# A change to a kernel

A Trainium2 kernel in raw Bass. Each change is traced through the code before it is run; then its result is given, and at the end why.

## The inputs

The reference program's inputs, by name, type and shape:

~~~text
x: float32 [8, 112, 512]
ctx_2048: float32 [8, 375, 512]
mask_BxS2_ik0: int32 [8, 375]
L0_xattn_ln1_w: float32 [512]
L0_xattn_ln1_b: float32 [512]
L0_xattn_ln2_w: float32 [512]
L0_xattn_ln2_b: float32 [512]
L0_xattn_maa_x: float32 [512]
L0_xattn_maa_w: float32 [512]
L0_xattn_maa_k: float32 [512]
L0_xattn_maa_v: float32 [512]
L0_xattn_maa_r: float32 [512]
L0_xattn_maa_g: float32 [512]
L0_xattn_maa_w1: float32 [512, 160]
L0_xattn_maa_w2: float32 [5, 32, 512]
L0_xattn_time_decay: float32 [512]
L0_xattn_decay_w1: float32 [512, 64]
L0_xattn_decay_w2: float32 [64, 512]
L0_xattn_faaaa: float32 [32, 16, 1]
L0_xattn_Wr: float32 [512, 512]
L0_xattn_Wk: float32 [512, 512]
L0_xattn_Wv: float32 [512, 512]
L0_xattn_Wg: float32 [512, 512]
L0_xattn_Wo: float32 [512, 512]
L0_xattn_gn_w: float32 [512]
L0_xattn_gn_b: float32 [512]
L0_xattn_fmaa_k: float32 [512]
L0_xattn_fmaa_r: float32 [512]
L0_xattn_fWk: float32 [512, 512]
L0_xattn_fWr: float32 [512, 512]
L0_xattn_fWv: float32 [512, 512]
L1_xattn_q_w: float32 [512, 512]
L1_xattn_q_b: float32 [512]
L1_xattn_kv_w: float32 [512, 1024]
L1_xattn_kv_b: float32 [1024]
L1_xattn_out_w: float32 [512, 512]
L1_xattn_out_b: float32 [512]
L1_xattn_postnorm_w: float32 [512]
L1_xattn_mlp_w1: float32 [512, 2048]
L1_xattn_mlp_b1: float32 [2048]
L1_xattn_mlp_w2: float32 [2048, 512]
L1_xattn_mlp_b2: float32 [512]
~~~

## The kernel

This version passes the check below. Parts that the changes do not touch are left out, as marked.

~~~python
from contextlib import ExitStack
import concourse.bass as bass
from concourse import mybir
F32 = mybir.dt.float32
F32R = mybir.dt.float32r
I32 = mybir.dt.int32
ALU = mybir.AluOpType
ACT = mybir.ActivationFunctionType
AX = mybir.AxisListType
P = 128
B, T, C = 8, 112, 512
NT = C // P
# ... lines 13 to 21 left out
FF = 4 * C
NF = FF // P
# ... lines 24 to 38 left out
BIG = ["Wv", "Wk", "Wr", "Wg", "Wo", "fWk", "fWr", "fWv", "kw", "vw", "qw", "ow"]
def build(nc, a, out):
    with ExitStack() as ctx:
# ... lines 42 to 74 left out
        FRONT, RAW, TAIL, ROOM_F, ROOM_S, ROOM_T, ROOM_E = 0, 8192, 16384, 24576, 31520, 40128, 47928
# ... lines 76 to 91 left out
        tail = view("tail", TAIL, [P, 4, NT, C])
        W = {n: front[:, i] for i, n in enumerate(BIG[0:4])}
        W.update({n: tail[:, i] for i, n in enumerate(BIG[4:8])})
        W.update({n: raw_w[:, i] for i, n in enumerate(BIG[8:12])})
# ... lines 96 to 167 left out
        lt_hi = room_t.take("lt_hi", [P, NT, T], F32R)
        w1 = view("w1", TAIL, [P, NF, NT, P])
        w2 = view("w2", FRONT + WORDS, [P, NF, C])
        room = Room(ROOM_F, lt_at)
        h1_hi = room.take("h1_hi", [P, B, NT, T], F32R)
        h1_lo = view("h1_lo", h1_at, [P, B, NT, T], F32R)
        w1_hi = [room.take(f"w1_hi{i}", [P, NT, P], F32R) for i in range(2)]
        w1_lo = [room.take(f"w1_lo{i}", [P, NT, P], F32R) for i in range(2)]
        hid, hid_lo, hid_hi = [], [], []
        for i in range(2):
            if i == 1:
                room = Room(hi1_at, hi1_at + NT * PAD)
            at = room.at
            hid.append(room.take(f"hid{i}", [P, BC * T]))
            hid_lo.append(view(f"hid_lo{i}", at, [P, BC * T], F32R))
        hid_hi = [room.take(f"hid_hi{i}", [P, BC * T], F32R) for i in range(2)]
        b1v = room.take("b1v", [P, NF])
        room = Room(ROOM_E, END)
        w2_hi = [room.take(f"w2_hi{i}", [P, C], F32R) for i in range(2)]
        w2_lo = [room.take(f"w2_lo{i}", [P, C], F32R) for i in range(2)]
        lat_all = room.take("lat_all", [T, BC, C])
        b2_rows = ob_rows
        bank = [ctx.enter_context(nc.psum_tensor(f"bank{i}", [P, 512], F32)) for i in range(8)]
        def tiles(i):
            return bank[i][:, 0:NT * T].rearrange("p (k t) -> p k t", k=NT)
        own_bank, mean_bank, var_bank = bank[5][:, 0:T], bank[5][:, 0:T], bank[4][:, 0:T]
        dec_bank = bank[1][:, 0:T]
        rt = tiles(3)
        decay = bank[6][:, 0:NT * T]
        names = """vec_loaded wv_loaded wg_loaded gnv_loaded wv_turned wg_turned const_loaded s0_loaded wk_loaded
            wr_loaded wlate_loaded raw_loaded ob_loaded
            xf_loaded xt_loaded xn_ready xnT_ready xa_ready
            sx_ready xxx_ready tp_ready t_ready m_ready mix_ready xj_ready pv_ready pk_ready pr_ready pg_ready
            vt_ready ks_ready th_ready gate_ready v_stored vb_loaded0 vb_loaded1 vb_loaded2 vb_loaded3 vb_loaded4 vb_loaded5
            a_ready s0_put s_ready prod_ready yacc_ready d1_ready dt_ready d2_ready w_exp decay_ready
            ruk_ready rkp_ready y1_ready y_ready gmean gcen gsq gvar gsd grstd yn_ready
            ya_ready yg_ready wo_ready x2_ready st2 mv2 ve2 rstd2 x2n_ready xcT_ready xc_ready sxc_ready xk_ready
            kkp_ready rrp_ready kk_relu kk_ready ffn_ready rrt_ready ffg lat_ready latT_ready latc_ready
            lat_stored latc_stored st1 mv1 ve1 rstd1 init_pool init_dve vbo_ready ob_ready
            wsplit_hi wsplit cx_loaded0 cx_loaded1 cx_hi_ready cx_ready kv_ready kv_kept qp_ready qt_ready
            mask_loaded0 mask_loaded1 mask_eq pad_ready s_done masked probs pt_ready pt_kept pvh rinv ri_ready ri_kept
            ao_ready lt_hi_ready lt_ready op_ready lat_back latob_ready x1_ready ve3 rstd3 x1n_ready h1T_ready h1_ready
            w1_loaded w2_loaded b1_loaded b2_loaded lat_back0 lat_back1 lat_back2 lat_back3 latb2_ready hp_ready
            hid_ready mo_ready h1_hi_ready h1_lo_ready w1_hi_ready w1_ready w2_hi_ready w2_ready hid_hi_ready
            hid_split step_done y2_ready out_stored0 out_stored1 out_stored2 out_stored3""".split()
        s = {n: sem(n) for n in names}
        def wait(engine, name, count):
            if count > 0:
                engine.wait_ge(s[name], count)
        def real(*sequences):
            return all(0 <= i < B for i in sequences)
        def kv_bank(b, n):
            return n % 2 if b == 0 else HID_BANK[n % 2]
        block = ctx.enter_context(nc.Block())
        @block.sync
        def _(sp):
            sp.dma_start(x_f[:, :], a["x"][0]).then_inc(s["xf_loaded"], 16)
            sp.dma_start(vec[:], a["vec"]).then_inc(s["vec_loaded"], 16)
            sp.dma_start(shifts[:], a["shifts"]).then_inc(s["vec_loaded"], 16)
            for dst, src in ((maa1, "maa1"), (dec1, "dec1"), (dec2, "dec2")):
                sp.dma_start(dst[:], a[src]).then_inc(s["const_loaded"], 16)
            sp.dma_start(maa2[:, 0, :], a["maa2"][0:P, :]).then_inc(s["const_loaded"], 16)
            sp.dma_start(maa2[0:DM, 1, :], a["maa2"][P:P + DM, :]).then_inc(s["const_loaded"], 16)
            sp.dma_start(staged["Wv"][:, :, :], a["wbig"][:, 0]).then_inc(s["wv_loaded"], 16)
            sp.dma_start(W["Wk"], a["wbig"][:, 1]).then_inc(s["wk_loaded"], 16)
            sp.dma_start(W["Wr"], a["wbig"][:, 2]).then_inc(s["wr_loaded"], 16)
            sp.dma_start(staged["Wg"][:, :, :], a["wbig"][:, 3]).then_inc(s["wg_loaded"], 16)
            sp.dma_start(s0[:], a["s0"]).then_inc(s["s0_loaded"], 16)
            def chunk(b, i):
                c, half, n = i // 2, i % 2, b * NCH + i
                wait(sp, "yacc_ready", (n - NBUF) // 2 + 1)
                src = v_scratch[b, c * P:(c + 1) * P, :].rearrange("(h a) t -> h a t", a=S)
                src = src[:, half * VS:(half + 1) * VS, :].rearrange("h a t -> h (a t)")
                sp.dma_start(scan[n % NBUF][:, :, :].rearrange("p a t -> p (a t)"),
                             src.unsqueeze(1).broadcast_to([HT, S, VS * T])
                             ).then_inc(s[f"vb_loaded{n % NBUF}"], 16)
            def late_weights():
                sp.dma_start(x_t[:, :], a["x"][0]).then_inc(s["xt_loaded"], 16)
                rows_of = a["wbig"][:, 4].rearrange("(h j k) m n -> j m h k n", j=NT, k=NT)
                for j in range(NT):
                    for m in range(NT):
                        p = j * H + m * HT
                        sp.dma_start(W["Wo"][p:p + HT, :, :], rows_of[j, m]).then_inc(s["wlate_loaded"], 16)
                with nc.allow_non_contiguous_dma(reason="two vectors, once"):
                    for i, n in enumerate(("gn_w", "gn_b")):
                        of = a["vec"][:, VECS.index(n)].rearrange("(h j k) m -> j m h k", j=NT, k=NT)
                        for j in range(NT):
# ... lines 255 to 260 stand in the diff
            def output_bias():
                sp.dma_start(ob_rows[:, :], a["out_b"].broadcast_to([T, C])).then_inc(s["ob_loaded"], 16)
            def load_context(b):
                p = b % 2
                if b >= 2:
                    wait(sp, "kv_ready", (b - 1) * NPC)
                    wait(sp, "qp_ready", b - 1)
                elif b == 1:
                    wait(sp, "d2_ready", B)
                    wait(sp, "pg_ready", B)
                    wait(sp, "pad_ready", 2)
                wait(sp, "latc_stored", 16 * (b + 1))
                sp.dma_start(cx[p][:, :, T:NKEY], a["ctxt"][b]).then_inc(s[f"cx_loaded{p}"], 16)
                sp.dma_start(cx[p][:, :, 0:T], latc_scratch[b]).then_inc(s[f"cx_loaded{p}"], 16)
            def load_mask(b):
                if b >= 2:
                    wait(sp, "masked", (b - 1) * NH)
                else:
                    wait(sp, "pad_ready", 4 + b)
                sp.dma_start(mask_i[b % 2][:, :], a["mask"][b:b + 1, :].broadcast_to([T, NCTX])
                             ).then_inc(s[f"mask_loaded{b % 2}"], 16)
            def load_latents(b):
                if b:
                    wait(sp, "h1T_ready", b)
                sp.dma_start(lat_in[:, :], lat_scratch[b]).then_inc(s["lat_back"], 16)
            def period(i):
                before, a_, b, d = i - 2, i - 1, i, i + 1
                if real(before):
                    wait(sp, "lat_ready", before + 1)
                    sp.dma_start(lat_scratch[before], lat[:, :]).then_inc(s["lat_stored"], 16)
                    wait(sp, "latc_ready", before + 1)
                    sp.dma_start(latc_scratch[before], latc[:, :, :]).then_inc(s["latc_stored"], 16)
                if real(d + 1):
                    wait(sp, "xn_ready", d + 1)
                    sp.dma_start(x_f[:, :], a["x"][d + 1]).then_inc(s["xf_loaded"], 16)
                if real(b):
                    chunk(b, 6)
                    chunk(b, 7)
                if real(a_, a_ + 1):
                    wait(sp, "x2_ready", a_ + 1)
                    sp.dma_start(x_t[:, :], a["x"][a_ + 1]).then_inc(s["xt_loaded"], 16)
                if real(d):
                    wait(sp, "vt_ready", d + 1)
                    by_quad = v_scratch[d].rearrange("(h j k) t -> j h k t", j=NT, k=NT)
                    for j in range(NT):
                        sp.dma_start(by_quad[j], vt[j * H:(j + 1) * H, :, 0:T]).then_inc(s["v_stored"], 16)
                    wait(sp, "v_stored", 16 * NT * (d + 1))
                    for n in range(NBUF):
                        chunk(d, n)
# ... lines 310 to 315 stand in the diff
                    attention_weight(i - 1)
                elif i == 1 + NT:
                    output_bias()
                    wait(sp, "pad_ready", 1)
                    load_context(0)
# ... lines 321 to 329 stand in the diff
                if real(b + 2):
                    load_context(b + 2)
                    load_mask(b + 2)
            wait(sp, "kv_ready", B * NPC)
            wait(sp, "qp_ready", B)
            sp.dma_start(w2[:, :, :], a["w2"]).then_inc(s["w2_loaded"], 16)
            load_latents(B - 1)
            sp.dma_start(b1v[:, :], a["b1"]).then_inc(s["b1_loaded"], 16)
            for b in range(BC):
                sp.dma_start(lat_all[:, b, :], lat_scratch[b]).then_inc(s[f"lat_back{b}"], 16)
            wait(sp, "latob_ready", B)
            sp.dma_start(b2_rows[:, :], a["b2"].broadcast_to([T, C])).then_inc(s["b2_loaded"], 16)
            for b in range(B):
                sp.wait_ge(s["y2_ready"], b + 1)
                sp.dma_start(out[b], lat_all[:, b % BC, :]).then_inc(s[f"out_stored{b % BC}"], 16)
                if b < BC:
                    sp.wait_ge(s[f"out_stored{b % BC}"], 16)
                    sp.dma_start(lat_all[:, b % BC, :], lat_scratch[b + BC]).then_inc(s[f"lat_back{b % BC}"], 16)
            for b in range(BC):
                sp.wait_ge(s[f"out_stored{b}"], 16 * B // BC)
        @block.gpsimd
        def _(pool):
            g = nc.gpsimd
            g.memset(ident[:, :], 0.0).then_inc(s["init_pool"], 1)
            g.memset(head_mean[:, :], 0.0).then_inc(s["init_pool"], 1)
            g.memset(place[:, :], 1.0).then_inc(s["init_pool"], 1)
            g.memset(neghalf[:, :], -0.5).then_inc(s["init_pool"], 1)
# ... lines 357 to 405 left out
            def period(i):
                a_, b, d = i - 1, i, i + 1
                if real(d):
                    rstd(1, d)
                if real(b):
                    for n in (2, 3, 4, 5):
                        scan_input(b, n)
                if real(a_):
                    rstd(2, a_)
                if real(d):
                    for j in (MIX_V, MIX_K, MIX_W):
                        mixed(d, j)
                if real(b):
                    scan_input(b, 6)
                    scan_input(b, 7)
                if real(d):
                    mixed(d, MIX_R)
                    mixed(d, MIX_G)
                    scan_input(d, 0)
                    scan_input(d, 1)
            for i in range(-1, B + 1):
                period(i)
# ... lines 428 to 440 left out
        def _(dve):
# ... lines 442 to 540 left out
            def latents(b):
# ... lines 542 to 546 left out
                wait(dve, "lat_stored", b * 16)
                wait(dve, "latT_ready", b)
                v.scalar_tensor_tensor(out=lat[:, :], in0=rr[:, :], scalar=0.5, in1=x2[:, :], op0=ALU.mult,
                                       op1=ALU.add).then_inc(s["lat_ready"], 1)
            def weight_low(n):
# ... lines 552 to 555 left out
                for k in range(NT):
                    i = v.tensor_tensor(w_lo[name][:, k, :], W[name][:, k, :], w_hi[name][:, k, :].bitcast(F32),
# ... lines 558 to 566 left out
            def out_bias():
                dve.wait_ge(s["ob_loaded"], 16)
                dve.wait_ge(s["vbo_ready"], 1)
                v.tensor_tensor(ob_rows[:, :], bank[2][0:T, :], ob_rows[:, :], ALU.add).then_inc(s["ob_ready"], 1)
            def period(i):
# ... lines 572 to 626 left out
                if real(b):
                    scan_chunk(b, 4)
                if real(a_):
                    channel_mix(a_)
                if i == B:
                    weight_low(3)
                    context_low(1)
                if real(b):
                    times_r(b, 4)
                    scan_chunk(b, 5)
                    times_r(b, 5)
                if real(d):
                    mix(d, MIX_R)
                    mix(d, MIX_G)
                if real(b):
                    for n in range(6, NCH):
                        scan_chunk(b, n)
                        times_r(b, n)
                if i == 3:
                    dve.wait_ge(s["wg_turned"], 1)
                    v.memset(cx[0][:, :, NKEY:PAD], 0.0).then_inc(s["pad_ready"], 1)
            dve.wait_ge(s["vec_loaded"], 32)
            dve.wait_ge(s["init_pool"], INIT)
            for i in range(-1, B):
                period(i)
            dve.wait_ge(s["pg_ready"], B)
            dve.wait_ge(s["d2_ready"], B)
# ... lines 654 to 661 stand in the diff
                v.tensor_scalar(mask_b[b % 2][:, T:NKEY], mask_i[b % 2][:, :], 0.0, MASKED, ALU.is_equal, ALU.mult
                                ).then_inc(s["mask_eq"], 1)
            def group_max(b, k, first=0, last=HG):
                if k == 0 and first == 0:
                    dve.wait_ge(s["mask_eq"], b + 1)
                    dve.wait_ge(s["pad_ready"], 5)
                dve.wait_ge(s["s_done"], b * NT + k + 1)
                for r in range(first, last):
                    h = k * HG + r
                    v.memset(waiter[:, h + 2:h + 3], 0.0)
                    v.tensor_tensor_reduce(sm[r], bank[r][0:T, 0:NKEY], mask_b[b % 2][:, :],
                                           -1.0 / DH, 3e38, ALU.add, ALU.min, nmax[:, h:h + 1]
                                           ).then_inc(s["masked"], 1)
            def inverse_sums(b):
                dve.wait_ge(s["probs"], b * NH + NH)
                v.reciprocal(rsum[:, 1, :], rsum[:, 0, :]).then_inc(s["rinv"], 1)
            def attention_output(b):
                dve.wait_ge(s["ri_kept"], b + 1)
                dve.wait_ge(s["pvh"], b * NT + NT)
                v.tensor_tensor(lt[:, :, :], tiles(4), lt[:, :, :], ALU.mult).then_inc(s["ao_ready"], 1)
            def attention_low(b):
                dve.wait_ge(s["lt_hi_ready"], b + 1)
                v.tensor_tensor(lt_lo[:, :, :], lt[:, :, :], lt_hi[:, :, :].bitcast(F32), ALU.subtract
                                ).then_inc(s["lt_ready"], 1)
            def rms_start(b):
                dve.wait_ge(s["op_ready"], b + 1)
                dve.wait_ge(s["latob_ready"], b + 1)
# ... lines 689 to 700 left out
            def w1_low(g, p, f):
                dve.wait_ge(s["w1_hi_ready"], g + 1)
                v.tensor_tensor(w1_lo[p][:, :, :], w1[:, bass.ds(f, 1)].rearrange("p f k n -> p (f k) n"),
                                w1_hi[p][:, :, :].bitcast(F32), ALU.subtract).then_inc(s["w1_ready"], 1)
            def w2_low(g, p, f):
                dve.wait_ge(s["w2_hi_ready"], g + 1)
                v.tensor_tensor(w2_lo[p][:, :], w2[:, bass.ds(f, 1)].rearrange("p f n -> p (f n)"),
                                w2_hi[p][:, :].bitcast(F32), ALU.subtract).then_inc(s["w2_ready"], 1)
            def attention(b):
# ... lines 710 to 720 left out
                else:
                    h1_low(1, 0, 2)
                    h1_low(2, 2, 4)
                    w1_low(0, 0, 0)
# ... lines 725 to 729 left out
                if b == B - 1:
                    w1_low(1, 1, 1)
                group_max(b, 3)
                inverse_sums(b)
            mask(0)
            def split_hidden(g, p):
                dve.wait_ge(s["hid_ready"], g + 1)
                v.tensor_copy(hid_hi[p][:, :], hid[p][:, :]).then_inc(s["hid_hi_ready"], 1)
                dve.wait_ge(s["hid_hi_ready"], g + 1)
                v.tensor_tensor(hid_lo[p][:, :], hid[p][:, :], hid_hi[p][:, :].bitcast(F32), ALU.subtract
                                ).then_inc(s["hid_split"], 1)
            def output_rows(n):
                for b in range(n * BC, (n + 1) * BC):
                    if b % BC < BC - 1:
                        dve.wait_ge(s["mo_ready"], n * (BC - 1) + b % BC + 1)
                    else:
                        dve.wait_ge(s["step_done"], (n + 1) * NF)
                    dve.wait_ge(s["latb2_ready"], b + 1)
                    buf = lat_all[:, b % BC, :]
                    v.tensor_tensor(buf, bank[OUT_BANK[b % BC]][0:T, :], buf, ALU.add).then_inc(s["y2_ready"], 1)
            def step(g, p, last=False):
                split_hidden(g, p)
                if not last:
                    w1_low(g + 2, p, (g + 2) % NF)
                if not last or p == 0:
                    w2_low(g + 1, 1 - p, (g + 1) % NF)
            for b in range(B):
                attention(b)
            w2_low(0, 0, 0)
            split_hidden(0, 0)
            attention_output(B - 1)
# ... lines 761 to 773 stand in the diff
            output_rows(0)
            w1_low(NF + 2, 0, 2)
            w2_low(NF + 1, 1, 1)
            step(NF + 1, 1)
            with dve.Fori(NF // 2 + 1, NF - 1) as i:
                step(dve.snap(2 * i), 0)
                step(dve.snap(2 * i + 1), 1)
            step(2 * NF - 2, 0, last=True)
            step(2 * NF - 1, 1, last=True)
            output_rows(1)
        @block.scalar
        def _(act):
            c_ = nc.scalar
            act.wait_ge(s["vec_loaded"], 32)
            act.wait_ge(s["init_pool"], INIT)
            def turned_weight(n, loaded, done):
                act.wait_ge(s[loaded], 16)
                for k in range(NT):
                    i = c_.copy(W[n][:, k, :].rearrange("p (a j h) -> p a j h", a=NT, j=NT),
                                staged[n][:, k, :].rearrange("p (h j a) -> p a j h", a=NT, j=NT))
                i.then_inc(s[done], 1)
            def columns(dst, src, scale, bias, done):
                for k in range(NT):
                    kw = {"bias": V[bias][:, k:k + 1]}
                    if scale is not None:
                        kw["scale"] = V[scale][:, k:k + 1]
                    i = c_.activation(dst[:, k, :], src[:, k, :], ACT.Identity, **kw)
# ... lines 801 to 870 left out
            def latent_columns(b):
                act.wait_ge(s["latT_ready"], b + 1)
                wait(act, "latc_stored", 16 * b)
                c_.copy(latc[:, :, :], tiles(5)).then_inc(s["latc_ready"], 1)
            def weight_high(n):
                name = ("kw", "vw", "qw", "ow")[n]
                act.wait_ge(s["raw_loaded"], 16 * NT)
                if n == 0:
                    act.wait_ge(s["pg_ready"], B)
                for k in range(NT):
                    i = c_.copy(w_hi[name][:, k, :], W[name][:, k, :])
# ... lines 882 to 893 left out
            def period(i):
# ... lines 895 to 953 left out
            for i in range(-1, B):
                period(i)
# ... lines 956 to 968 left out
                weight_high(3)
                relu_squares(a_)
                kv_keep(0, 7)
                second_gate(a_)
                context_high(1)
                query_columns(0)
                latent_columns(a_)
            last_period()
            def exps(b, k):
                for r in range(HG):
                    h = k * HG + r
                    act.wait_ge(s["masked"], b * NH + h + 1)
                    c_.activation(sm[r], sm[r], ACT.Exp, bias=nmax[:, h:h + 1], scale=-1.0,
                                  accum_out=rsum[:, 0, h:h + 1]).then_inc(s["probs"], 1)
            def keep_turned(b, k):
                if b or k:
                    act.wait_ge(s["pvh"], b * NT + k)
                for r in range(HG):
                    act.wait_ge(s["pt_ready"], b * NH + k * HG + r + 1)
                    c_.copy(pts[0:KT_ROWS, r], tiles(r)[0:KT_ROWS]).then_inc(s["pt_kept"], 1)
            def keep_inverse(b):
                act.wait_ge(s["ri_ready"], b + 1)
                wait(act, "op_ready", b)
                c_.copy(lt[:, :, :], tiles(0)).then_inc(s["ri_kept"], 1)
            def attention_high(b):
                act.wait_ge(s["ao_ready"], b + 1)
                c_.copy(lt_hi[:, :, :], lt[:, :, :]).then_inc(s["lt_hi_ready"], 1)
# ... lines 996 to 1001 stand in the diff
                i.then_inc(s["h1_ready"], 1)
            def h1_high(first, last):
                act.wait_ge(s["h1_ready"], last)
                c_.copy(h1_hi[:, first:last], h1[:, first:last]).then_inc(s["h1_hi_ready"], 1)
            def w1_high(p, f):
                c_.copy(w1_hi[p][:, :, :], w1[:, bass.ds(f, 1)].rearrange("p f k n -> p (f k) n")
                        ).then_inc(s["w1_hi_ready"], 1)
            def w2_high(p, f):
                c_.copy(w2_hi[p][:, :], w2[:, bass.ds(f, 1)].rearrange("p f n -> p (f n)")
                        ).then_inc(s["w2_hi_ready"], 1)
            def attention(b):
                more = real(b + 1)
                if b:
                    attention_high(b - 1)
                exps(b, 0)
                if more:
                    kv_keep(b + 1, 0)
                keep_turned(b, 0)
                if more:
                    kv_keep(b + 1, 1)
                else:
                    act.wait_ge(s["kv_ready"], B * NPC)
                    act.wait_ge(s["qp_ready"], B)
                    act.wait_ge(s["pvh"], (B - 1) * NT)
                    h1_high(0, 2)
                exps(b, 1)
                if more:
                    kv_keep(b + 1, 2)
                else:
                    h1_high(2, 4)
                    act.wait_ge(s["w1_loaded"], 16)
                    w1_high(0, 0)
                keep_turned(b, 1)
                if more:
                    kv_keep(b + 1, 3)
                else:
                    w1_high(1, 1)
                if b:
                    mlp_input(b - 1)
                exps(b, 2)
                if more:
                    kv_keep(b + 1, 4)
                keep_turned(b, 2)
                if more:
# ... lines 1046 to 1051 stand in the diff
                    query_columns(b + 1)
                keep_turned(b, 3)
# ... lines 1054 to 1061 stand in the diff
            def hidden(g, p, first=False):
                act.wait_ge(s["hp_ready"], g + 1)
                if not first:
                    act.wait_ge(s["step_done"], g - 1)
                c_.activation(hid[p][:, :], bank[HID_BANK[p]][:, 0:BC * T], ACT.Gelu_apprx_tanh,
                              bias=b1v[:, bass.ds(g % NF, 1)]).then_inc(s["hid_ready"], 1)
            for b in range(B):
                attention(b)
            attention_high(B - 1)
            w1_high(0, 2)
            w2_high(1, 1)
            def step(g, p, first=False, last=False):
                hidden(g, p, first)
                if not last:
                    w1_high(p, (g + 2) % NF)
                if not last or p == 0:
                    if not first or p == 1:
# ... lines 1079 to 1087 stand in the diff
            step(2 * NF - 1, 1, last=True)
        @block.tensor
        def _(pe):
            t_ = nc.tensor
            def turned(dst, src, done):
                for k in range(NT):
                    i = t_.transpose(tiles(dst)[:, k, :], src[:, k * P:(k + 1) * P], ident[0:T, 0:T])
                i.then_inc(s[done], 1)
            def to_columns(dst, w, x, done):
                for m in range(NT):
                    for k in range(NT):
                        i = t_.matmul(tiles(dst)[:, m, :], w[:, k, m * P:(m + 1) * P], x[:, k, :],
                                      start=k == 0, stop=k == NT - 1)
                i.then_inc(s[done], 1)
            def to_rows(dst, w, x, done):
                for k in range(NT):
                    i = t_.matmul(bank[dst][0:T, :], x[:, k, :], w[:, k, :], start=k == 0, stop=k == NT - 1)
                i.then_inc(s[done], 1)
            def input_turned(d):
                pe.wait_ge(s["xn_ready"], d + 1)
                wait(pe, "mix_ready", d * NMIX)
                turned(2, rows_f, "xnT_ready")
            def adapter_inputs(d):
                if d == 0:
                    pe.wait_ge(s["const_loaded"], 16 * 5)
                pe.wait_ge(s["xxx_ready"], d + 1)
                wait(pe, "w_exp", d)
# ... lines 1115 to 1130 left out
                        r = j % 4 * DM
                        i = t_.matmul(tiles(MIX_BANK[j])[:, m, :], maa2[r:r + DM, j // 4, m * P:(m + 1) * P],
                                      t4[r:r + DM, j // 4, :], start=True, stop=True)
                        if m == NT - 1:
                            i.then_inc(s["m_ready"], 1)
            def value_product(d):
                if d == 0:
                    pe.wait_ge(s["wv_turned"], 1)
                pe.wait_ge(s["xj_ready"], d * NMIX + MIX_V + 1)
                to_columns(0, W["Wv"], xj[:, MIX_V % 3], "pv_ready")
            def key_product(d):
                if d == 0:
                    pe.wait_ge(s["wk_loaded"], 16)
                pe.wait_ge(s["xj_ready"], d * NMIX + MIX_K + 1)
                to_columns(2, W["Wk"], xj[:, MIX_K % 3], "pk_ready")
            def decay_in(d):
                pe.wait_ge(s["xj_ready"], d * NMIX + MIX_W + 1)
                for k in range(NT):
                    i = t_.matmul(dec_bank[0:DD, :], dec1[:, k, :], xj[:, MIX_W % 3, k, :],
                                  start=k == 0, stop=k == NT - 1)
                i.then_inc(s["d1_ready"], 1)
            def decay_out(d):
                if d == 0:
                    pe.wait_ge(s["init_dve"], 1)
                pe.wait_ge(s["dt_ready"], d + 1)
                for m in range(NT):
                    i = t_.matmul(tiles(1)[:, m, :], dec2[:, m * P:(m + 1) * P], dt65[:, :], start=True, stop=True)
                i.then_inc(s["d2_ready"], 1)
            def receptance_product(b):
                if b == 0:
                    pe.wait_ge(s["wr_loaded"], 16)
                pe.wait_ge(s["xj_ready"], b * NMIX + MIX_R + 1)
                wait(pe, "prod_ready", b * NCH)
                to_columns(3, W["Wr"], xj[:, MIX_R % 3], "pr_ready")
            def gate_product(b):
                if b == 0:
                    pe.wait_ge(s["wg_turned"], 1)
                pe.wait_ge(s["xj_ready"], b * NMIX + MIX_G + 1)
                to_columns(0, W["Wg"], xj[:, MIX_G % 3], "pg_ready")
            def sum_pair(b, c):
                pe.wait_ge(s["prod_ready"], b * NCH + 2 * c + 2)
                if c == 0:
                    wait(pe, "y_ready", b)
                w = H - HT - c * HT
                for j in range(NT):
                    p = j * H
                    quad = scan[(b * NCH + 2 * c + j // 2) % NBUF][:, j % 2 * NT:(j % 2 + 1) * NT, :]
                    i = t_.matmul(tiles(7)[p:p + H], place[:, w:w + H], quad, start=c == 0, stop=c == NT - 1)
                i.then_inc(s["yacc_ready"], 1)
            def own_sums(b):
                pe.wait_ge(s["ruk_ready"], b + 1)
                wait(pe, "gcen", b)
                wait(pe, "latc_ready", b - 1)
                for c in range(NT):
                    w = H - HT - c * HT
                    for j in range(NT):
                        p = j * H
                        i = t_.matmul(own_bank[p:p + H, :], place[:, w:w + H], ruk[:, c, :],
                                      start=c == 0, stop=c == NT - 1)
                i.then_inc(s["rkp_ready"], 1)
            def head_means(dst, src, done):
                for k in range(NT):
                    i = t_.matmul(dst, head_mean[:, :], src[:, k, :], start=k == 0, stop=k == NT - 1)
                i.then_inc(s[done], 1)
            def means(b):
                pe.wait_ge(s["y_ready"], b + 1)
                wait(pe, "rrt_ready", b)
                head_means(mean_bank, y_cols, "gmean")
            def variances(b):
                pe.wait_ge(s["gsq"], b + 1)
                wait(pe, "ffg", b)
# ... lines 1202 to 1208 stand in the diff
                pe.wait_ge(s["x2n_ready"], b + 1)
                wait(pe, "y1_ready", min(b + 2, B))
# ... lines 1211 to 1216 stand in the diff
                pe.wait_ge(s["xk_ready"], 2 * b + 2)
                to_rows(5, W["fWr"], xk[:, 1], "rrp_ready")
            def hidden_values(b):
                pe.wait_ge(s["kk_ready"], b + 1)
                to_rows(4, W["fWv"], kk, "ffn_ready")
            def latents_turned(b):
                pe.wait_ge(s["lat_ready"], b + 1)
                wait(pe, "gcen", min(b + 2, B))
                turned(5, lat, "latT_ready")
            def value_bias():
                pe.wait_ge(s["raw_loaded"], 16 * NT)
                pe.wait_ge(s["mix_ready"], B * NMIX)
                for k in range(NT):
                    i = t_.matmul(bank[2][0:T, :], V["v_b"][:, k:k + 1].broadcast_to([P, T]), W["ow"][:, k, :],
                                  start=k == 0, stop=k == NT - 1)
                i.then_inc(s["vbo_ready"], 1)
            def period(i):
                before, a_, b, d = i - 2, i - 1, i, i + 1
                if real(a_):
                    means(a_)
                if real(b):
                    receptance_product(b)
                if real(a_):
                    variances(a_)
                if real(b):
                    gate_product(b)
                if real(before):
# ... lines 1244 to 1356 left out
            for i in range(-1, B):
                period(i)
# ... lines 1359 to 1401 left out
            def hidden_product(n, g, p, first=False):
                pe.wait_ge(s["w1_ready"], g + 1)
                if not first:
                    pe.wait_ge(s["hid_ready"], g - 1)
                wh, wl = w1_hi[p], w1_lo[p]
                for k in range(NT):
                    for w, x in ((wh, h1_hi), (wh, h1_lo), (wl, h1_hi)):
                        i = t_.matmul(bank[HID_BANK[p]][:, 0:BC * T], w[:, k, :], x[:, n * BC:(n + 1) * BC, k, :],
                                      start=k == 0 and w is wh and x is h1_hi, stop=k == NT - 1 and w is wl)
                i.then_inc(s["hp_ready"], 1)
            def output_products(n, g, p, start=False, stop=False):
                pe.wait_ge(s["hid_split"], g + 1)
                pe.wait_ge(s["w2_ready"], g + 1)
                xh, xl, wh, wl = hid_hi[p], hid_lo[p], w2_hi[p], w2_lo[p]
                for b in range(BC):
                    if n and start:
                        pe.wait_ge(s["y2_ready"], b + 1)
                    for x, w in ((xh, wh), (xh, wl), (xl, wh)):
                        i = t_.matmul(bank[OUT_BANK[b]][0:T, :], x[:, b * T:(b + 1) * T], w[:, :],
                                      start=start and x is xh and w is wh, stop=stop and x is xl)
                    if b == BC - 1:
                        i.then_inc(s["step_done"], 1)
                    elif stop:
                        i.then_inc(s["mo_ready"], 1)
            def attention(b):
                more = real(b + 1)
                scores(b, 0)
                if more:
                    kv(b + 1, 0)
                probs_turned(b, 0)
                if more:
# ... lines 1433 to 1437 left out
                if more:
                    kv(b + 1, 2)
                probs_turned(b, 1)
                if more:
# ... lines 1442 to 1446 left out
                if more:
                    kv(b + 1, 4)
                else:
                    pe.wait_ge(s["h1_lo_ready"], 2)
                    hidden_product(0, 0, 0, first=True)
                probs_turned(b, 2)
                if more:
                    kv(b + 1, 5)
                weighted(b, 2)
                scores(b, 3)
                if more:
                    kv(b + 1, 6)
                    query(b + 1)
                else:
                    hidden_product(0, 1, 1, first=True)
                probs_turned(b, 3)
                if more:
                    kv(b + 1, 7)
                sums_turned(b)
                weighted(b, 3)
            for b in range(B):
                attention(b)
            pe.wait_ge(s["ri_kept"], B)
            for n in range(2):
                g = n * NF
                output_products(n, g, 0, start=True)
                hidden_product(n, g + 2, 0)
# ... lines 1474 to 1483 stand in the diff
                output_products(n, g + NF - 2, 0)
                if n == 0:
                    pe.wait_ge(s["h1_lo_ready"], 3)
                    hidden_product(1, NF, 0)
                output_products(n, g + NF - 1, 1, stop=True)
                if n == 0:
                    hidden_product(1, NF + 1, 1)
def kernel(**inputs):
    import numpy as np
    import concourse.bacc as bacc
    from concourse.bass_utils import run_bass_kernel_spmd as run
    i = {k: np.asarray(v) for k, v in inputs.items()}
    L0 = {k[len("L0_xattn_"):]: v for k, v in i.items() if k.startswith("L0_xattn_")}
    L1 = {k[len("L1_xattn_"):]: v for k, v in i.items() if k.startswith("L1_xattn_")}
    def cols(v):
        return v.reshape(-1, P).T
    def wt(w):
        return w.reshape(-1, P, w.shape[1]).transpose(1, 0, 2)
    kv_w = L1["kv_w"].reshape(C, C, 2)
    kv_b = L1["kv_b"].reshape(C, 2)
    vecs = dict(ln1_w=L0["ln1_w"], ln1_b=L0["ln1_b"], ln2_w=L0["ln2_w"], ln2_b=L0["ln2_b"], maa_x=L0["maa_x"],
                faaaa=L0["faaaa"].reshape(C), gn_w=L0["gn_w"], gn_b=L0["gn_b"], fmaa_k=L0["fmaa_k"],
                fmaa_r=L0["fmaa_r"], q_b=L1["q_b"], k_b=kv_b[:, 0], v_b=kv_b[:, 1], post_w=L1["postnorm_w"],
                **{"maa_" + n: L0["maa_" + n] for n in "vkwrg"})
    big = dict(Wv=L0["Wv"].T, Wk=L0["Wk"].T, Wr=L0["Wr"].T, Wg=L0["Wg"].T, Wo=L0["Wo"].T, fWk=L0["fWk"].T,
               fWr=L0["fWr"].T, fWv=L0["fWv"].T, kw=kv_w[:, :, 0], vw=kv_w[:, :, 1], qw=L1["q_w"], ow=L1["out_w"])
    order = [2, 1, 0, 3, 4]
    maa1 = L0["maa_w1"].reshape(C, NMIX, DM)[:, order].reshape(C, NMIX * DM)
    c = i["ctx_2048"]
    arrays = dict(
# ... lines 1514 to 1523 left out
        wbig=np.stack([wt(big[n]) for n in BIG], 1),
        w1=wt(L1["mlp_w1"]).reshape(P, NT, NF, P).transpose(0, 2, 1, 3), w2=wt(L1["mlp_w2"]), b1=cols(L1["mlp_b1"]),
# ... lines 1526 to 1536 left out
~~~

## The check

Each version is built for the chip and then run in the instruction-level simulator with its race detector on. The run must end, and the outputs must be finite and agree with the reference within bounds. A version can fail by a data race, a semaphore race, a deadlock, NaN or inf, wrong values, a read of memory that it has not written, or a refusal by the build. The simulator fills memory that was never written with NaN and refuses most reads of bytes that still belong to an earlier tile. The race detector takes semaphore waits and drains, with what follows from them, as order. Queue order serves between TensorE's matmuls and transposes, except in the row-tile case below; on another engine it does not order a compute instruction's write after an earlier compute instruction's read, whatever the distance. It also counts as data races, when nothing orders them, two engines on one PSUM bank and 32-partition quadrant, reads included; two matmuls from different row tiles of one tiling mode into one bank and quadrant; and two Pool instructions in which different Q7 cores both read or both write the same 16 partitions, the cores being counted from each operand's start partition. A wait on an engine's compute instruction covers its earlier compute instructions. Most reads of SBUF or PSUM bytes last written under another tensor's name are refused, padding included.

## Change 1, to the kernel above

~~~diff
--- before.py
+++ after.py
@@ -255,6 +255,7 @@
                             for m in range(NT):
                                 p = j * H + m * HT
                                 sp.dma_start(gnv[p:p + HT, i, :], of[j, m]).then_inc(s["gnv_loaded"], 16)
+            def tail_weights():
                 sp.dma_start(tail[:, 1:4], a["wbig"][:, 5:8]).then_inc(s["wlate_loaded"], 16)
             def attention_weight(n):
                 sp.dma_start(raw_w[:, n], a["wbig"][:, 8 + n]).then_inc(s["raw_loaded"], 16)
@@ -310,6 +311,7 @@
             period(-1)
             late_weights()
             period(0)
+            tail_weights()
             for i in range(1, B):
                 period(i)
                 if i < 1 + NT:
@@ -321,9 +323,9 @@
             load_context(1)
             period(B)
             load_mask(0)
+            period(B + 1)
             wait(sp, "ffn_ready", B)
             sp.dma_start(w1[:, :, :, :], a["w1"]).then_inc(s["w1_loaded"], 16)
-            period(B + 1)
             load_mask(1)
             for b in range(B - 1):
                 load_latents(b)
@@ -654,8 +656,6 @@
             v.memset(cx[1][:, :, NKEY:PAD], 0.0).then_inc(s["pad_ready"], 1)
             period(B)
             latents(B - 1)
-            dve.wait_ge(s["latT_ready"], B)
-            dve.wait_ge(s["lat_stored"], 16 * B)
             v.memset(mask_b[1][:, 0:T], 0.0).then_inc(s["pad_ready"], 1)
             def mask(b):
                 dve.wait_ge(s[f"mask_loaded{b % 2}"], 16 * (b // 2 + 1))
@@ -761,13 +761,13 @@
             attention_low(B - 1)
             w1_low(2, 0, 2)
             w2_low(1, 1, 1)
+            step(1, 1)
             rms_start(B - 1)
-            split_hidden(1, 1)
             rms_end(B - 1)
-            w1_low(3, 1, 3)
-            w2_low(2, 0, 2)
+            step(2, 0)
+            step(3, 1)
             h1_low(3, 4, 8)
-            with dve.Fori(1, NF // 2) as i:
+            with dve.Fori(2, NF // 2) as i:
                 step(dve.snap(2 * i), 0)
                 step(dve.snap(2 * i + 1), 1)
             split_hidden(NF, 0)
@@ -996,6 +996,7 @@
             def mlp_input(b):
                 act.wait_ge(s["h1T_ready"], b + 1)
                 if b == 0:
+                    act.wait_ge(s["lat_stored"], 16 * B)
                     act.wait_ge(s["latc_stored"], 16 * B)
                 for k in range(NT):
                     i = c_.activation(h1[:, b, k, :], tiles(7)[:, k, :], ACT.Copy, scale=V["post_w"][:, k:k + 1])
@@ -1046,6 +1047,9 @@
                     kv_keep(b + 1, 5)
                 if real(b + 2):
                     context_high(b + 2)
+                if not more:
+                    act.wait_ge(s["w2_loaded"], 16)
+                    w2_high(0, 0)
                 exps(b, 3)
                 if more:
                     kv_keep(b + 1, 6)
@@ -1054,8 +1058,6 @@
                 if more:
                     kv_keep(b + 1, 7)
                 else:
-                    act.wait_ge(s["w2_loaded"], 16)
-                    w2_high(0, 0)
                     act.wait_ge(s["b1_loaded"], 16)
                     hidden(0, 0, first=True)
                 keep_inverse(b)
@@ -1079,9 +1081,11 @@
                         act.wait_ge(s["step_done"], g)
                     w2_high(1 - p, (g + 1) % NF)
             step(1, 1, first=True)
+            step(2, 0)
             mlp_input(B - 1)
+            step(3, 1)
             h1_high(4, 8)
-            with act.Fori(1, NF - 1) as i:
+            with act.Fori(2, NF - 1) as i:
                 step(act.snap(2 * i), 0)
                 step(act.snap(2 * i + 1), 1)
             step(2 * NF - 2, 0, last=True)
@@ -1202,7 +1206,7 @@
                 head_means(var_bank, y_cols, "gvar")
             def block_output(b):
                 if b == 0:
-                    pe.wait_ge(s["wlate_loaded"], 16 * (NT * NT + 1))
+                    pe.wait_ge(s["wlate_loaded"], 16 * NT * NT)
                 pe.wait_ge(s["yg_ready"], b + 1)
                 to_rows(4, W["Wo"], yg, "wo_ready")
             def second_turned(b):
@@ -1211,6 +1215,8 @@
                 wait(pe, "latc_ready", b)
                 turned(5, rows_t, "xcT_ready")
             def hidden_keys(b):
+                if b == 0:
+                    pe.wait_ge(s["wlate_loaded"], 16 * (NT * NT + 1))
                 pe.wait_ge(s["xk_ready"], 2 * b + 1)
                 to_columns(4, W["fWk"], xk[:, 0], "kkp_ready")
             def hidden_gate(b):
@@ -1474,10 +1480,14 @@
                 if n == 0:
                     output_projection(B - 1)
                 output_products(n, g + 1, 1)
+                hidden_product(n, g + 3, 1)
                 if n == 0:
+                    output_products(n, g + 2, 0)
                     mlp_input(B - 1)
-                hidden_product(n, g + 3, 1)
-                with pe.Fori(g // 2 + 1, g // 2 + NF // 2 - 1) as i:
+                    hidden_product(n, g + 4, 0)
+                    output_products(n, g + 3, 1)
+                    hidden_product(n, g + 5, 1)
+                with pe.Fori(g // 2 + 2 - n, g // 2 + NF // 2 - 1) as i:
                     for p in range(2):
                         output_products(n, pe.snap(2 * i + p), p)
                         hidden_product(n, pe.snap(2 * i + p + 2), p)
~~~

### Trace

1. Hunks in diff order.
 - SP: the load of `tail[:, 1:4]` leaves `late_weights` for a new `tail_weights`. It still increments `wlate_loaded`.
 - SP: `tail_weights()` is called after `period(0)`.
 - SP: `period(B + 1)` moves ahead of the `w1` load (latent stores, `lat_stored`, `latc_stored`).
 - DVE: waits on `latT_ready` and `lat_stored` go, before the memset of `mask_b[1][:, 0:T]`.
 - DVE: steps 1 to 3 are rearranged around `rms_start`/`rms_end`; the loop starts at 2.
 - ACT: `mlp_input(0)` gains a wait on `lat_stored`.
 - ACT: `w2_high(0, 0)` moves before `exps(b, 3)`.
 - ACT: `step(2, 0)` and `step(3, 1)` are peeled; the loop starts at 2.
 - PE: `block_output(0)` waits for `16 * NT * NT`; `hidden_keys(0)` waits for the full count.
 - PE: two more MLP steps are peeled for n = 0; the loop start becomes `g // 2 + 2 - n`.

2. Counts on `wlate_loaded`. NT = 512 // 128 = 4. `late_weights` issues `sp.dma_start(W["Wo"][p:p + HT, :, :], rows_of[j, m]).then_inc(s["wlate_loaded"], 16)` 16 times, giving 256. `tail_weights` gives one more 16, giving 272. `hidden_keys(0)` waits for 16 * 17 = 272, the grand total, which only all 17 transfers together can reach. That wait is sound and precedes the first printed use of fWk. `hidden_gate` and `hidden_values` of the same block depend on later data, and fWr and fWv arrive in the same transfer.

3. The other threshold: `pe.wait_ge(s["wlate_loaded"], 16 * NT * NT)` is 256, meant to say that all 16 pieces of Wo landed. Question: can increments from the tail transfer help reach 256? The tail transfer adds up to 16. Fifteen complete Wo pieces give 240; with the tail's 16 the value is 256 while the sixteenth Wo piece is still in flight. The Trainium skill's DMA page says that completion is not FIFO per issuing engine, and that two DMAs in flight on one semaphore can fill each other's count. Being earlier in SP's queue therefore does not settle it.

4. Does something order the Wo completions before the tail issue, or the PE wait before it? SP between the two runs `period(0)`: before = -2, a_ = -1, b = 0, d = 1. Its waits are `xn_ready` 2, the `yacc_ready` counts in `chunk(0, 6)`, `chunk(0, 7)` and the chunks of sequence 1, `vt_ready` 2, and `v_stored` 16 * NT * 2. The x_t load is skipped, since `real(-1, 0)` is false. None is `wlate_loaded`.

5. Could one of those waits follow PE's 256 wait transitively? `block_output(0)` needs `yg_ready` 1, made from sequence 0's finished output after its scan. SP needs `vt_ready` 2, the values of sequence 1, and `yacc_ready` up to the pairs of sequence 0. In `chunk(1, n)` the wait is (8 + n - NBUF) // 2 + 1; with the six names `vb_loaded0` to `vb_loaded5`, NBUF is 6, and n = 5 gives 7 // 2 + 1 = 4, which is sequence 0's last pair. `yacc_ready` 4 is a PE instruction in `sum_pair(0, 3)`, and `means(0)` waits for `y_ready`, made after it, so `block_output(0)` comes later still. SP can issue the tail load without PE having passed the 256 wait.

6. No other printed line waits on `wlate_loaded`. The left-out lines include PE's, DVE's and ACT's periods, yet a wait for Wo before the first Wo use would have no evident place there; in the printed code the first user waits in `block_output`. `gnv_loaded` is a different semaphore. So the 256 wait is unordered against the tail's increment, on any schedule. The old code waited for 272, where every increment was needed, so the split creates the ambiguity.

7. `period(B + 1)` earlier: before = 7, so SP waits for `lat_ready` 8 and `latc_ready` 8 before loading `w1`. In the printed lines DVE's `latents(7)` waits only for `lat_stored` 112 and `latT_ready` 7, and ACT's `latent_columns(7)` needs PE's turn of lat. `load_mask(0)` is issued before and needs `pad_ready` 4, which comes before DVE's `period(B)` ends. None of these needs `w1`, so no cycle closes.

8. Removed DVE waits: the memset of `mask_b[1][:, 0:T]` is no longer behind `latT_ready` 8 and `lat_stored` 128. Whether `mask_b[1]` shares bytes with `lat` rests on the left-out layout lines. The new ACT wait on `lat_stored` in `mlp_input(0)` suggests that the bytes concerned are h1's. This stays undecided and is not counted as a finding.

9. MLP order with NF = 2048 // 128 = 16. For n = 0, PE runs output 0, hidden 2, the projection, output 1, hidden 3, output 2, `mlp_input(7)`, hidden 4, output 3, hidden 5, then i = 2..6 (outputs 4..13, hidden 6..15). For n = 1 the loop starts at 8 + 2 - 1 = 9, as before. DVE runs step 1 (split 1, w1_low 3, w2_low 2), rms of 7, step 2 (split 2, w1_low 4, w2_low 3), step 3 (w1_low 5, w2_low 4), then i = 2..7. ACT runs steps 1 and 2, then `mlp_input(7)`, then 3.

10. Deadlock test: PE's output 2 needs `hid_split` 3 from DVE step 2, which follows rms of 7; that needs `op_ready` 8, issued earlier by PE. ACT's `hidden(2)` needs `hp_ready` 3 and `step_done` 1, both earlier. ACT's `mlp_input(7)` needs PE's turn, which follows output 2, whose `hid_ready` 3 comes from ACT step 2, placed before. Hidden 4 needs `w1_ready` 5, from DVE step 2 with ACT's `w1_high` of step 2. Hidden 5 needs `w1_ready` 6, from DVE step 3 and ACT step 3, whose `hidden(3)` needs `hp_ready` 4 and `step_done` 2. This closes.

11. `w2_high(0, 0)` earlier: it waits for `w2_loaded`, whose SP load waits for `kv_ready` 64-style totals and `qp_ready` 8, reached before the last attention's third group. ACT itself waits for those same counts before `h1_high(0, 2)`. No cycle.

12. Weighing: the forecast is a failure at the `wlate_loaded` wait of 256, early in the run and independent of schedule as a matter of ordering. A possible overlap behind the removed DVE waits ranks below it. The ambiguous wait itself is met first, so a semaphore race is the expected report.

Verdict before the run: it fails with a semaphore race (chance of passing: 8 in 100).

### Result

The version failed with a semaphore race.

~~~text
SemaphoreRace: PE (I-4893) waits for semaphore $110 wlate_loaded >= 256, which can be met by SP (I-175) (incremented it to 16), SP (I-176) (incremented it to 32), SP (I-177) (incremented it to 48), SP (I-178) (incremented it to 64), SP (I-179) (incremented it to 80), SP (I-180) (incremented it to 96), SP (I-181) (incremented it to 112), SP (I-182) (incremented it to 128), SP (I-183) (incremented it to 144), SP (I-184) (incremented it to 160), SP (I-185) (incremented it to 176), SP (I-186) (incremented it to 192), SP (I-187) (incremented it to 208), SP (I-188) (incremented it to 224), SP (I-189) (incremented it to 240), SP (I-190) (incremented it to 256) and also by SP (I-176) (incremented it to 32), SP (I-177) (incremented it to 48), SP (I-178) (incremented it to 64), SP (I-179) (incremented it to 80), SP (I-180) (incremented it to 96), SP (I-181) (incremented it to 112), SP (I-182) (inc
~~~

## Trying a fix

Step 3 found this: PE's `wlate_loaded` wait for 256 can count the tail transfer in place of a Wo piece; the message is cut before that increment. SP must see 256 before issuing the tail load, which orders its increment after all sixteen counted ones without another semaphore.

~~~diff
--- before.py
+++ after.py
@@ -257,4 +257,5 @@
                                 sp.dma_start(gnv[p:p + HT, i, :], of[j, m]).then_inc(s["gnv_loaded"], 16)
             def tail_weights():
+                sp.wait_ge(s["wlate_loaded"], 16 * NT * NT)
                 sp.dma_start(tail[:, 1:4], a["wbig"][:, 5:8]).then_inc(s["wlate_loaded"], 16)
             def attention_weight(n):
~~~

At SP's new wait only the sixteen Wo loads can have incremented the semaphore, so 256 means all of them. The tail's increment follows, and 272 keeps its meaning. The Wo loads depend on nothing later, so no cycle arises. The remaining risk is a hidden overlap behind the removed DVE waits, since `mask_b[1]`, `mask_i[1]` or `lat_in` may share bytes with `lat` in the left-out layout; passing remains more likely. Chance of passing: 75 in 100.

The patched version passed the check.

The pass confirms that SP's wait orders the tail's increment after the sixteen counted ones; the patched version was not run on a chip. The patch cures the fault and keeps the later tail load. It adds a wait to SP: the tail load and `period(1)` now come behind `wlate_loaded` 256. A semaphore of the tail's own would avoid that. The forecast's doubt about shared bytes guessed at the left-out layout; no overlap was reported.

## Why change 1 failed

The deciding rule comes from the message and the Trainium skill's DMA page: DMA completion is not FIFO per issuing engine, and DMAs in flight on one semaphore can fill each other's count. Before the change PE waited for the full total, so no increment was spare. This was not run on a chip.

The trace in hindsight. Step 3 decided it. Steps 4 and 5 rightly found no SP wait on `wlate_loaded` or behind PE's 256 wait; 7 // 2 + 1 = 4 recounts, though NBUF as 6 is inferred from names. Step 7 says `pad_ready` 4 "comes before DVE's `period(B)` ends": the increments printed before that end are only two, for `cx[0]` and `cx[1]`, so the others likely stand in left-out lines. Its "waits only" for `latents(7)` also rests on left-out lines. Step 8's doubt: the patched version still lacks the removed DVE waits and passed, so in the simulator it is settled as no fault. The deadlock checks of steps 9 to 11 agree with that pass.

To carry over. When a wait for at least a count takes in only part of a semaphore's increments, check that each increment it does not count is ordered after the counted ones or after the wait itself; otherwise that increment can stand in for a missing one.
